# A change to a kernel

A Trainium2 kernel in raw Bass. Each change is traced through the code before it is run; then its result is given, and at the end why.

## The inputs

From the reference program:

~~~python
kernel_name = 'mk_gnn_preln_d4_gnn_r32_4327f1'
~~~

The reference program's inputs, by name, type and shape:

~~~text
x: float32 [3125, 256]
src: int32 [53125]
dst: int32 [53125]
edge_attr_16: float32 [53125, 16]
edge_weight: float32 [53125]
L0_gnn_W_prop_src: float32 [256, 8]
L0_gnn_W_attn_src: float32 [256, 8]
L0_gnn_W_attn_dst: float32 [256, 8]
L0_gnn_W_attn_edge: float32 [16, 8]
L0_gnn_bn_gamma: float32 [8]
L0_gnn_bn_beta: float32 [8]
L0_gnn_W_agg: float32 [8, 256]
L0_gnn_b_agg: float32 [256]
L0_gnn_W_apply_dst: float32 [256, 256]
L0_gnn_b_apply_dst: float32 [256]
L0_gnn_W_apply: float32 [256, 256]
L0_gnn_b_apply: float32 [256]
L1_gnn_W_w: float32 [256, 256]
L1_gnn_W_b: float32 [256]
L1_gnn_a: float32 [256]
L2_gnn_W_neigh: float32 [256, 256]
L2_gnn_W_self: float32 [256, 256]
L2_gnn_b_self: float32 [256]
L3_gnn_W_l: float32 [256, 256]
L3_gnn_b_l: float32 [256]
L3_gnn_W_r: float32 [256, 256]
L3_gnn_b_r: float32 [256]
L3_gnn_att: float32 [8, 32]
L3_gnn_bias: float32 [256]
~~~

## The kernel

This version passes the check below. Parts that the changes do not touch are left out, as marked.

~~~python
import concourse.bass as bass
from concourse import mybir
from contextlib import ExitStack
P = 128
NN = 3125
NE = 53125
D = 256
NT = -(-NN // P)
NP = NT * P
ET = -(-NE // (32 * P)) * 32
EP = ET * P
CU = 16
CI = ET // (2 * CU)
U = 8
SETS = 4
WI = ET // (SETS * U)
RU = 8
RI = ET // (2 * RU)
ACCW = NP + P
# ... lines 20 to 23 left out
XLW = D + 8
f32 = mybir.dt.float32
bf16 = mybir.dt.bfloat16
i32 = mybir.dt.int32
# ... lines 28 to 30 left out
IOA = bass.IndirectOffsetOnAxis
class Link:
    def __init__(self, eng, sem):
        self.eng, self.sem, self.n = eng, sem, 0
# ... lines 35 to 38 left out
class Env:
    pass
def bc_mid(ap, n):
# ... lines 42 to 47 stand in the diff
    g = env
    ready = g.sem("const_ready")
    loaded = g.sem("index_loaded")
    with nc.Block() as block:
        @block.gpsimd
        def _(e):
# ... lines 54 to 58 left out
            e.memset(g.ident[:, :], 0.0).then_inc(ready, 1)
# ... lines 60 to 67 left out
        def _(e):
            e.dma_start(g.X[:, :, :], A["x"].rearrange("(j p) d -> p j d", p=P)).then_inc(loaded, 16)
            e.dma_start(g.src_t[:, :], A["src_t"][:, :]).then_inc(loaded, 16)
            e.dma_start(g.dst_t[:, :], A["dst_t"][:, :]).then_inc(loaded, 16)
            e.dma_start(g.src_c[:, :], A["src_c"][:, :]).then_inc(loaded, 16)
            e.wait_ge(loaded, 64)
def stage_norm(nc, env, name, rows=None):
# ... lines 75 to 78 left out
    with ExitStack() as own:
# ... lines 80 to 82 left out
        rstd = own.enter_context(nc.sbuf_tensor(name + "_rstd", [P, NT], f32))
        shift = own.enter_context(nc.sbuf_tensor(name + "_shift", [P, NT], f32))
        with nc.Block() as block:
# ... lines 86 to 104 left out
            def _(e):
                e.wait_ge(moments, 1)
                e.activation(rstd[:, :], rstd[:, :], ACT.Sqrt).then_inc(root, 1)
                e.wait_ge(moments, 2)
                for j in range(NT):
                    e.activation(H[:, j, :], g.X[:, j, :], ACT.Relu, bias=shift[:, j:j + 1],
                                 scale=rstd[:, j:j + 1]).then_inc(h_ready, 1)
            @block.tensor
            def _(e):
                for j in range(NT):
                    e.wait_ge(h_ready, j + 1)
                    if j >= 4:
                        e.wait_ge(kept, j - 3)
                    e.transpose(g.ps[j % 4][:, 0:P], H[:, j, 0:P], g.ident[:, :])
                    e.transpose(g.ps[j % 4][:, P:D], H[:, j, P:D], g.ident[:, :]).then_inc(flipped, 1)
            if rows is not None:
                @block.sync
                def _(e):
                    e.wait_ge(h_ready, NT)
                    e.dma_start(rows.rearrange("(j p) d -> p j d", p=P), H[:, :, :]).then_inc(stored, 16)
                    e.wait_ge(stored, 16)
def stage_tables0(nc, env, A):
# ... lines 127 to 129 left out
    with ExitStack() as own:
        W = own.enter_context(nc.sbuf_tensor("t0_W", [P, 2, 24], f32))
        T = own.enter_context(nc.sbuf_tensor("t0_T", [P, NT, 16], f32))
        with nc.Block() as block:
            @block.sync
            def _(e):
                for n, name in enumerate(("L0_gnn_W_attn_src", "L0_gnn_W_prop_src", "L0_gnn_W_attn_dst")):
                    e.dma_start(W[:, :, 8 * n:8 * n + 8],
                                A[name].rearrange("(h p) m -> p h m", p=P)).then_inc(loaded, 16)
                e.wait_ge(kept, NT)
                e.dma_start(g.T0.rearrange("(j p) w -> p j w", p=P), T[:, :, :]).then_inc(stored, 16)
                e.wait_ge(stored, 16)
# ... lines 142 to 152 left out
            def _(e):
                for j in range(NT):
                    e.wait_ge(product, j + 1)
                    e.tensor_copy(T[:, j, :], g.ps[j % 4][:, 0:16])
                    e.tensor_copy(g.AD[:, j, :], g.ps[j % 4][:, 16:24]).then_inc(kept, 1)
class Narrow:
    def __init__(self, g, nc, own, name, w):
        self.idx = own.enter_context(nc.sbuf_tensor(name + "_idx", [P, 2, CU], i32))
        self.rows = own.enter_context(nc.sbuf_tensor(name + "_rows", [P, 2, CU, w], f32))
        self.landed = [g.sem(f"{name}_landed{s}") for s in range(2)]
        self.staged, self.seen = g.sem(name + "_staged"), g.sem(name + "_seen")
# ... lines 164 to 166 left out
        at = turn * (2 * CU) + s * CU
# ... lines 168 to 174 left out
        at = turn * (2 * CU) + s * CU
# ... lines 176 to 190 left out
        at = turn * (2 * CU) + s * CU
# ... lines 192 to 206 left out
def stage_rank(nc, env, A):
    g = env
    sem = g.sem
# ... lines 210 to 221 left out
    with ExitStack() as own:
        def sb(n, shape, dt=f32):
            return own.enter_context(nc.sbuf_tensor("rk_" + n, shape, dt))
# ... lines 225 to 237 left out
        run = sb("run", [P, 2, NT])
        row = sb("row", [P, 2, RU * P], i32)
        rlo = sb("rlo", [P, RU * P], i32)
        base = g.win_d[:, 0:2 * RU * NT].rearrange("p (s i c) -> p s i c", s=2, c=NT)
# ... lines 242 to 252 left out
            def _(e):
                pool_gather(e, n, g.src_c, g.T0[:, :], g.GAT)
# ... lines 255 to 414 left out
class Order:
    def __init__(self, sb, name):
        self.fm, self.fneg, self.last, self.gm = (sb(f"{name}_{x}", [P, ET]) for x in ("fm", "fneg", "last", "gm"))
        self.fmT, self.fnegT, self.gmT = (sb(f"{name}_{x}", [8, P]) for x in ("fmT", "fnegT", "gmT"))
# ... lines 419 to 441 left out
    for mask, row in ((o.fm, o.fmT), (o.fneg, o.fnegT), (o.gm, o.gmT)):
# ... lines 443 to 468 left out
def seg_softmax(e, g, link, flip, exp, w, o, S, M, V, carry, weight=None, eps=None):
# ... lines 470 to 484 left out
class Lookup:
# ... lines 486 to 490 left out
        self.row = sb(name + "_row", [P, 2, RU * P], bf16)
# ... lines 492 to 514 left out
    def vector(self, e, g, high, out):
        def prepare(k, s):
            at = bass.ds(k * (2 * RU) + s * RU, RU)
# ... lines 518 to 523 left out
        def finish(k, s):
# ... lines 525 to 537 left out
        for s in range(2):
            e.sem_inc(self.looked[s], 1)
# ... lines 540 to 547 left out
    def tensor(self, e, g):
        e.wait_ge(self.split, 1)
        with e.Fori(0, RI) as k:
            for s in range(2):
                e.wait_ge(self.hot_ready[s], k + 1)
                for i in range(RU):
                    n = self.w * NT
                    o = g.ps[s * 4 + i // self.per][:, (i % self.per) * n:(i % self.per + 1) * n]
                    for part in range(3):
                        m = e.matmul(o, lhsT=self.hot[:, s, i * P:(i + 1) * P],
# ... lines 558 to 563 stand in the diff
                                     g.sem("at_kept"))
    with ExitStack() as own:
# ... lines 566 to 569 left out
            def _(e):
                e.dma_start(attr[:, :, :], A["attr"].rearrange("g r p -> r g p")).then_inc(loaded, 16)
                e.wait_ge(zeroed, 1)
                for n in range(8):
                    e.dma_start(W[16 * n:16 * n + 16, 8 * n:8 * n + 8], A["L0_gnn_W_attn_edge"][:, :])\
                        .then_inc(loaded, 16)
            @block.vector
            def _(e):
                e.memset(W[:, :], 0.0).then_inc(zeroed, 1)
                for n in range(ET // 64 + 1):
                    m = min(64, ET - 64 * n)
                    if m > 0:
                        e.wait_ge(product, n + 1)
                        e.tensor_copy(REC[:, 64 * n:64 * n + m, 2:10],
                                      g.ps[n][:, 0:8 * m].rearrange("p (j h) -> p j h", h=8)).then_inc(kept, 1)
# ... lines 585 to 596 left out
    sem = g.sem
# ... lines 598 to 633 left out
            def _(e):
                e.wait_ge(exp_asked, 1)
                e.activation(g.PD[:, :, :], g.PD[:, :, :], ACT.Exp).then_inc(exp_done, 1)
# ... lines 637 to 673 left out
                kinds = ORDER_FLIPS + [("base", 0)] + scan_flips(8, 5)
# ... lines 675 to 684 left out
def stage_by_src(nc, env):
    g = env
    sem = g.sem
# ... lines 688 to 691 left out
    with ExitStack() as own:
        def sb(name, shape, dt=f32):
            return own.enter_context(nc.sbuf_tensor("bs_" + name, shape, dt))
# ... lines 695 to 697 left out
        tiles = sb("tiles", [P, 2, ET])
# ... lines 699 to 705 left out
            def _(e):
                e.wait_ge(stored, 16)
                for j in range(NT):
                    e.indirect_dma_start(out=g.LT[:, j, :], out_offset=None, in_=g.LSD[:, :],
                                         in_offset=IOA(ap=g.end_s[:, j:j + 1], axis=0)).then_inc(ends, 16)
                e.wait_ge(ends, 16 * NT)
# ... lines 712 to 735 left out
            def _(e):
                e.wait_ge(exp_asked, 1)
                e.activation(g.T3[:, :, :], g.T3[:, :, :], ACT.Exp).then_inc(exp_done, 1)
                e.wait_ge(exp_asked, 2)
                e.activation(g.T2[:, :, :], g.T2[:, :, :], ACT.Ln).then_inc(exp_done, 1)
# ... lines 741 to 783 left out
                def turn(m):
                    e.wait_ge(slices, 16 * (m + 1) if m else 32)
                    for i in range(4):
                        ins = e.transpose(g.ps[i][:, m * P:m * P + TQ], part[:, m, i, :], g.ident[0:TQ, 0:TQ])
                    ins.then_inc(turned, 1)
                kinds = ORDER_FLIPS + [("base", 0), ("low", 0), ("low", 1)] + scan_flips(8, 3)
# ... lines 790 to 808 left out
    sem = g.sem
# ... lines 810 to 817 left out
            def _(e):
                e.wait_ge(stored, 16)
                for j in range(NT):
                    e.indirect_dma_start(out=g.MSG[:, j, :], out_offset=None, in_=g.MSD[:, :],
                                         in_offset=IOA(ap=g.end_d[:, j:j + 1], axis=0)).then_inc(rows_in, 16)
                e.wait_ge(rows_in, 16 * NT)
            @block.scalar
            def _(e):
                e.wait_ge(root_asked, 1)
                e.activation(g.T3[:, :, :], g.T3[:, :, :], ACT.Exp).then_inc(root_done, 1)
                e.wait_ge(root_asked, 2)
                e.activation(g.PD[:, :, :], g.PD[:, :, :], ACT.Sqrt).then_inc(root_done, 1)
# ... lines 830 to 848 left out
            def _(e):
                look.load_rows(e, g.SLOW)
                e.wait_ge(summed, 1)
                e.dma_start(g.MSD.rearrange("(p j) w -> p j w", j=ET), g.T1[:, :, :]).then_inc(stored, 16)
                e.wait_ge(stored, 16)
            @block.tensor
            def _(e):
                look.tensor(e, g)
                tensor_flips(e, g, asked, answered, scan_flips(8, 1))
def stage_update0(nc, env, A):
    g = env
    sem = g.sem
    loaded, flipped, kept, linked, asked, root_done = (sem("u0_loaded"), sem("u0_flipped"), sem("u0_kept"),
                                                       sem("u0_linked"), sem("u0_ask"), sem("u0_root"))
    ready, first, act_in, turned, act_t, second, done = (sem("u0_ready"), sem("u0_first"), sem("u0_act"),
                                                         sem("u0_turned"), sem("u0_act_t"), sem("u0_second"),
                                                         sem("u0_done"))
    with ExitStack() as own:
        def sb(name, shape):
            return own.enter_context(nc.sbuf_tensor("u0_" + name, shape, f32))
        M, C = sb("M", [8, NP]), sb("C", [8, NP])
# ... lines 870 to 873 left out
        with nc.Block() as block:
# ... lines 875 to 931 left out
            def _(e):
# ... lines 933 to 938 left out
                for j in range(NT + 2):
                    if j < NT:
                        if j >= 2:
                            e.wait_ge(act_in, j - 1)
                        at = slice(j * P, (j + 1) * P)
                        e.matmul(g.ps[j % 2][:, 0:D], lhsT=M[:, at], rhs=Wa[:, :], start=True, stop=False)
                        e.matmul(g.ps[j % 2][:, 0:D], lhsT=g.HT[:, 0, at], rhs=Wd[:, 0, :], start=False, stop=False)
                        e.matmul(g.ps[j % 2][:, 0:D], lhsT=g.HT[:, 1, at], rhs=Wd[:, 1, :], start=False, stop=True)\
                            .then_inc(first, 1)
                    if 1 <= j <= NT:
# ... lines 949 to 953 left out
                        e.transpose(g.ps[2 + i % 2][:, P:D], R[:, i % 2, P:D], g.ident[:, :]).then_inc(turned, 1)
                    if j >= 2:
# ... lines 956 to 958 left out
                            e.wait_ge(done, i - 1)
                        e.matmul(g.ps[4 + i % 2][:, 0:D], lhsT=RT[:, i % 2, 0:P], rhs=Wo[:, 0, :], start=True,
# ... lines 961 to 967 stand in the diff
                                                                           "_linked", "_ready", "_stored"))
    with ExitStack() as own:
        W = own.enter_context(nc.sbuf_tensor(name + "_W", [P, 2, D], f32))
# ... lines 971 to 977 stand in the diff
                e.dma_start(b[:, :], bc_row(bias)).then_inc(loaded, 16)
                n = 2
                for q, parts in enumerate(vec):
                    for at, part in parts:
                        e.dma_start(v[:, q, at:at + part.shape[0]], bc_row(part)).then_inc(loaded, 16)
                        n += 1
                e.wait_ge(loaded, 16 * n)
                e.sem_inc(ready, 1)
                e.wait_ge(ready, 2)
                e.dma_start(table.rearrange("(j p) d -> p j d", p=P), T[:, :, 0:row]).then_inc(stored, 16)
# ... lines 988 to 999 left out
            def _(e):
                link = Link(e, linked)
                e.wait_ge(ready, 1)
                for j in range(NT):
                    e.wait_ge(product, j + 1)
                    e.tensor_tensor(T[:, j, 0:D], g.ps[j % 4][:, 0:D], b[:, :], ALU.add).then_inc(kept, 1)
                e.wait_ge(kept, NT)
                for q in range(len(vec)):
                    link(e.tensor_tensor(tmp[:, :, :], T[:, :, 0:D], bc_mid(v[:, q, :], NT), ALU.mult))
                    link(e.tensor_reduce(V[q], tmp[:, :, :].rearrange("p j (n c) -> p j n c", n=groups), AX.X,
                                         ALU.add))
# ... lines 1011 to 1017 stand in the diff
                                                    sem("e1_exp_ask"), sem("e1_exp"))
    zero_ready, zeroed, filled, expanded, soft, stored = (
        sem("e1_zero"), sem("e1_zeroed"), sem("e1_filled"), sem("e1_expanded"), sem("e1_soft"), sem("e1_stored"))
    with ExitStack() as own:
# ... lines 1022 to 1027 stand in the diff
            @block.sync
            def _(e):
                e.wait_ge(zero_ready, 1)
                e.dma_start(g.Z2.rearrange("(p j) w -> p j w", j=ET), V[:, :, :]).then_inc(zeroed, 16)
# ... lines 1032 to 1035 left out
                e.dma_start(AL.rearrange("(p j) w -> p j w", j=ET), TG[:, :, :]).then_inc(stored, 16)
                e.wait_ge(stored, 16)
            @block.gpsimd
            def _(e):
                e.wait_ge(zeroed, 16)
                for j in range(NT):
# ... lines 1042 to 1047 stand in the diff
                e.activation(TG[:, :, :], TG[:, :, :], ACT.Exp).then_inc(exp_done, 1)
            @block.vector
            def _(e):
                link = Link(e, linked)
                flip, exp = Asks(e, asked, answered), Asks(e, exp_asked, exp_done)
                link(e.memset(V[:, :, :], 0.0))
                e.sem_inc(zero_ready, 1)
# ... lines 1055 to 1058 left out
                seg_scan(e, g, link, flip, 2, False, ALU.mult, ALU.add, g.os.fm, g.os.fmT, 0.0, M, S, carry)
                link(e.tensor_tensor(TG[:, :, :], TG[:, :, :], S[:, :, :], ALU.add))
                link(e.scalar_tensor_tensor(TG[:, :, :], TG[:, :, :], 0.2, TG[:, :, :], ALU.mult, ALU.max))
                seg_softmax(e, g, link, flip, exp, 2, g.os, TG, M, V, carry)
                e.sem_inc(soft, 1)
            @block.tensor
# ... lines 1065 to 1084 stand in the diff
    landed, hot, scaled, w_in = ([sem(f"{name}_{x}{s}") for s in range(SETS)]
                                 for x in ("landed", "hot", "scaled", "w_in"))
    staged, seen, spread = sem(name + "_staged"), sem(name + "_seen"), sem(name + "_spread")
    summed, added = sem(name + "_summed"), sem(name + "_added")
    CREDIT = SETS * U
    PI = 0 if pre is None else pre.shape[1] // CREDIT
    with ExitStack() as own:
        def sb(n, shape, dt=f32):
            return own.enter_context(nc.sbuf_tensor(f"{name}_{n}", shape, dt))
        idx = sb("idx", [P, SETS, U], i32)
        G = sb("G", [P, SETS, U, row])
        if OH is None:
# ... lines 1097 to 1107 stand in the diff
            @block.gpsimd
            def _(e):
                def gather(k, first=False):
                    for s in range(SETS):
                        if not first:
                            e.wait_ge(summed, k * CREDIT + (s + 1) * U)
                        e.tensor_copy(idx[:, s, :], index[:, bass.ds(k * (SETS * U) + s * U, U)])\
                            .then_inc(staged, 1)
                        e.wait_ge(staged, (k - PI) * SETS + (s + 1))
                        e.sem_inc(seen, 1)
                        for i in range(U):
                            e.indirect_dma_start(out=G[:, s, i, :], out_offset=None, in_=table,
                                                 in_offset=IOA(ap=idx[:, s, i:i + 1], axis=0))\
                                .then_inc(landed[s], 16)
# ... lines 1122 to 1126 left out
                def _(e):
                    w_t = weights.rearrange("(t p) w -> p t w", p=P)
                    with e.Fori(0, WI) as k:
                        for s in range(SETS):
                            e.wait_ge(summed, k * CREDIT + (s + 1) * U)
                            e.dma_start(W[:, s, :, :], w_t[:, bass.ds(k * (SETS * U) + s * U, U), :])\
                                .then_inc(w_in[s], 16)
            if heads == 2:
                @block.scalar
                def _(e):
                    def turn(k, there):
                        for s in range(SETS):
# ... lines 1139 to 1141 left out
                            rows = rows_of(k, s, there)
# ... lines 1143 to 1148 left out
            if heads == 8:
                @block.scalar
                def _(e):
                    with e.Fori(0, WI) as k:
                        for s in range(SETS):
                            e.wait_ge(summed, k * CREDIT + (s + 1) * U)
                            for i in range(U):
                                ins = e.activation(OH[:, s, i, :], g.iota_row[:, :], ACT.Abs, scale=-1.0,
                                                   bias=lrel[:, bass.ds(k * CREDIT + (s * U + i), 1)])
                            ins.then_inc(spread, 1)
                            e.wait_ge(spread, k * SETS + (s + 1))
                            e.activation(OH[:, s, :, :], OH[:, s, :, :], ACT.Relu, scale=-1.0,
                                         bias=g.ones[:, 0:1]).then_inc(hot[s], 1)
            @block.vector
            def _(e):
# ... lines 1164 to 1167 left out
                def prepare(k, s, there):
                    at = bass.ds(k * CREDIT + s * U, U)
# ... lines 1170 to 1176 left out
                    else:
                        e.wait_ge(summed, k * CREDIT + (s + 1) * U)
                        e.tensor_tensor(OH[:, s, :, :], bc_mid(g.iota_row[:, :], U), bc_last(lrel[:, at], P),
                                        ALU.is_equal).then_inc(hot[s], 1)
                def turn(k, there=False, next_there=False, last=False):
                    for s in range(SETS):
# ... lines 1183 to 1186 left out
                        _, places = nc.values_load_multi_w_load_instructions(
                            base[0:1, bass.ds(k * CREDIT + s * U, U)], engines=[mybir.EngineType.DVE],
                            min_val=0, max_val=NP - 1)
                        for i in range(U):
                            t = k * CREDIT + (s * U + i)
                            e.wait_ge(summed, t + (CREDIT + 1))
                            e.wait_ge(added, t + 4)
                            w = acc[:, :, bass.ds(places[i], P)]
# ... lines 1195 to 1204 stand in the diff
            @block.tensor
            def _(e):
                for n in range(CREDIT):
                    e.sem_inc(summed, 1)
                def turn(k, there):
                    for s in range(SETS):
                        e.wait_ge(hot[s], k + 1)
                        if weights is not None:
                            e.wait_ge(scaled[s], k + 1)
                        elif not there:
                            e.wait_ge(landed[s], (k - PI) * (16 * U) + 16 * U)
# ... lines 1216 to 1222 stand in the diff
                            m.then_inc(summed, 1)
                turns(e, turn)
def stage_update1(nc, env, acc):
    g = env
    loaded, linked, turned, done = g.sem("u1_loaded"), g.sem("u1_linked"), g.sem("u1_turned"), g.sem("u1_done")
    with ExitStack() as own:
        WH = own.enter_context(nc.sbuf_tensor("u1_WH", [P, NT, D], f32))
        lone = own.enter_context(nc.sbuf_tensor("u1_lone", [P, NT], f32))
        with nc.Block() as block:
            @block.sync
            def _(e):
                e.dma_start(WH[:, :, :], g.WHD.rearrange("(j p) d -> p j d", p=P)).then_inc(loaded, 16)
# ... lines 1235 to 1253 left out
def stage_update2(nc, env, A, acc):
    g = env
    loaded, linked, product, done, added = (g.sem("u2_loaded"), g.sem("u2_linked"), g.sem("u2_product"),
                                            g.sem("u2_done"), g.sem("u2_added"))
    with ExitStack() as own:
# ... lines 1259 to 1262 left out
        with nc.Block() as block:
            @block.sync
            def _(e):
                e.dma_start(Wn[:, :, :], A["L2_gnn_W_neigh"].rearrange("(h p) m -> p h m", p=P)).then_inc(loaded, 16)
                e.dma_start(Ws[:, :, :], A["L2_gnn_W_self"].rearrange("(h p) m -> p h m", p=P)).then_inc(loaded, 16)
                e.dma_start(b[:, :], bc_row(A["L2_gnn_b_self"])).then_inc(loaded, 16)
            @block.tensor
            def _(e):
                e.wait_ge(loaded, 48)
                for j in range(NT):
                    at = slice(j * P, (j + 1) * P)
# ... lines 1274 to 1281 left out
            def _(e):
# ... lines 1283 to 1287 left out
                for j in range(NT):
                    e.wait_ge(product, j + 1)
                    e.scalar_tensor_tensor(g.X[:, j, :], g.ps[j % 2][:, 0:D], rdeg[:, j:j + 1], g.X[:, j, :],
                                           ALU.mult, ALU.add).then_inc(added, 1)
                    e.wait_ge(added, j + 1)
                    e.tensor_tensor(g.X[:, j, :], g.X[:, j, :], g.ps[2 + j % 2][:, 0:D], ALU.add).then_inc(done, 1)
def stage_border(nc, env, T):
    g = env
    zeroed, stored = g.sem("b3_zeroed"), g.sem("b3_stored")
    with nc.Block() as block:
        @block.vector
        def _(e):
            e.memset(T[:, 0, :], 0.0).then_inc(zeroed, 1)
        @block.sync
        def _(e):
# ... lines 1303 to 1309 stand in the diff
        [sem(f"s3_{x}{s}") for s in range(SETS)]
        for x in ("landed", "free", "hot", "row", "win", "sc_ready", "sc_out"))
    staged, seen, att_in = sem("s3_staged"), sem("s3_seen"), sem("s3_att")
    summed, drained, weighed = sem("s3_summed"), sem("s3_drained"), sem("s3_weighed")
    BANKS, PER = 8, SETS * U
    with ExitStack() as own:
        def sb(n, shape, dt=f32):
# ... lines 1317 to 1323 stand in the diff
        SC = sb("SC", [P, SETS, U, 8])
# ... lines 1325 to 1341 stand in the diff
                with e.Fori(0, WI) as k:
                    for s in range(SETS):
                        e.wait_ge(free[s], k + 1)
                        e.dma_start(rowb[:, s, :], bc_row(A["dst_row"][bass.ds(k * (PER * P) + s * U * P, U * P)]))\
                            .then_inc(row_in[s], 16)
                        _, places = nc.values_load_multi_w_load_instructions(
                            g.base_d[0:1, bass.ds(k * PER + s * U, U)], engines=[mybir.EngineType.SP],
                            min_val=0, max_val=NP - 1)
                        for i in range(U):
                            e.dma_start(XR[:, s, i, :], g.XRD[bass.ds(places[i], P), :]).then_inc(win_in[s], 16)
            @block.scalar
            def _(e):
                sc_t = g.SCD.rearrange("(t p) w -> p t w", p=P)
                def store(k, s):
                    e.wait_ge(sc_ready[s], k * 3 + 3)
                    e.dma_start(sc_t[:, bass.ds(k * PER + s * U, U), :], SC[:, s, :, :]).then_inc(sc_out[s], 16)
                for n in range(BANKS):
                    e.sem_inc(drained, 1)
                with e.Fori(0, WI) as k:
                    for s in range(SETS):
                        e.wait_ge(weighed, k * SETS + (s + 1))
                        for i in range(U):
                            t = k * PER + (s * U + i)
                            bank = g.ps[(s * U + i) % BANKS]
# ... lines 1366 to 1374 left out
            def _(e):
# ... lines 1376 to 1381 left out
                def finish(k, s, first):
# ... lines 1383 to 1395 left out
                    e.sem_inc(weighed, 1)
                def turn(k, first=False, last=False):
                    for s in range(SETS):
                        if s < SETS - 1:
                            one_hot(k, s + 1)
                        elif not last:
                            one_hot(k + 1, 0)
                        finish(k, s, first)
                for s in range(SETS):
                    e.sem_inc(free[s], 1)
                for s in range(2):
                    e.sem_inc(weighed, 1)
                one_hot(0, 0)
                turn(0, first=True)
                with e.Fori(1, WI - 1) as k:
                    turn(k)
# ... lines 1412 to 1429 stand in the diff
        sem("x3_loaded"), sem("x3_linked"), sem("x3_ask"), sem("x3_answer"), sem("x3_act_ask"), sem("x3_act"),
        sem("x3_soft"), sem("x3_stored"))
    with ExitStack() as own:
        def sb(n, shape):
# ... lines 1434 to 1440 stand in the diff
                e.dma_start(ew[:, :], A["ew"][:, :]).then_inc(loaded, 16)
                e.wait_ge(soft, 1)
                e.dma_start(g.WD.rearrange("(p j) w -> p j w", j=ET), S[:, :, :]).then_inc(stored, 16)
                e.wait_ge(stored, 16)
            @block.scalar
            def _(e):
                e.wait_ge(act_asked, 1)
                e.activation(lw[:, :], lw[:, :], ACT.Ln).then_inc(act_done, 1)
                e.wait_ge(act_asked, 2)
                e.activation(S[:, :, :], S[:, :, :], ACT.Exp).then_inc(act_done, 1)
# ... lines 1451 to 1461 left out
            def _(e):
                tensor_flips(e, g, asked, answered, scan_flips(8, 4))
# ... lines 1464 to 1471 left out
            def _(e):
                e.dma_start(b[:, :], bc_row(A["L3_gnn_bias"])).then_inc(loaded, 16)
                o = out.rearrange("(j p) d -> p j d", p=P)
                for n in range(5):
                    e.wait_ge(done, 5 * n + 5)
                    e.dma_start(o[:, 5 * n:5 * n + 5, :], g.X[:, 5 * n:5 * n + 5, :]).then_inc(stored, 16)
                e.wait_ge(stored, 80)
# ... lines 1479 to 1488 left out
            def _(e):
                link = Link(e, linked)
                e.wait_ge(loaded, 16)
                link(e.tensor_tensor(g.X[:, :, :], g.X[:, :, :], bc_mid(b[:, :], NT), ALU.add))
                for j in range(NT):
                    e.wait_ge(turned, j + 1)
                    e.tensor_tensor(g.X[:, j, :], g.X[:, j, :], g.ps[j % 4][:, 0:D], ALU.add).then_inc(done, 1)
def build(nc, A, out):
    with ExitStack() as stack:
        g = Env()
        def run(stage, *args):
            taken = []
            def sem(name):
                taken.append(nc.alloc_semaphore(name=name))
                return taken[-1]
            g.sem = sem
            stage(nc, g, *args)
            nc.all_engine_barrier()
            nc.clear_and_free_semaphores(taken)
            nc.all_engine_barrier()
        def sb(name, shape, dt=f32):
            return stack.enter_context(nc.sbuf_tensor(name, shape, dt))
        def dram(name, shape, dt=f32):
            return nc.dram_tensor(name, shape, dt, kind="Internal").ap()
        g.ps = [stack.enter_context(nc.psum_tensor(f"ps{i}", [P, 512], f32)) for i in range(8)]
# ... lines 1514 to 1528 stand in the diff
                                      dram("XRD", (NP + P, XLW)))
        g.Z2, g.ALD = dram("Z2", (EP, 2)), dram("ALD", (EP, 2))
# ... lines 1531 to 1542 stand in the diff
                run(stage_norm, "n0")
                run(stage_tables0, A)
                run(stage_rank, A)
                g.PD, g.T1, g.T2 = (layer0_sb(x, [P, ET, 8]) for x in ("PD", "T1", "T2"))
                with ExitStack() as own:
                    REC = own.enter_context(nc.sbuf_tensor("REC", [P, ET, NRW], f32))
                    run(stage_attr, A, REC)
                    run(stage_edges0, A, REC)
                g.T3 = layer0_sb("T3", [P, ET, 8])
                run(stage_by_src)
# ... lines 1553 to 1587 stand in the diff
    import concourse.bacc as _bacc
    from concourse import mybir as _mybir
    from concourse.bass_utils import run_bass_kernel_spmd as _run
    def edges(a, fill):
        padded = _np.full((EP,) + a.shape[1:], fill, a.dtype)
# ... lines 1593 to 1612 left out
    for name, a in laid.items():
        a = _np.ascontiguousarray(a)
        arrays[f"in_{name}_dram"] = a
        args[name] = nc.dram_tensor(f"in_{name}_dram", a.shape, _mybir.dt.from_np(a.dtype),
# ... lines 1617 to 1621 left out
~~~

## The check

Each version is built for the chip and then run in the instruction-level simulator with its race detector on. The run must end, and the outputs must be finite and agree with the reference within bounds. A version can fail by a data race, a semaphore race, a deadlock, NaN or inf, wrong values, a read of memory that it has not written, or a refusal by the build. The simulator fills memory that was never written with NaN and refuses most reads of bytes that still belong to an earlier tile. The race detector takes semaphore waits and drains, with what follows from them, as order. Queue order serves between TensorE's matmuls and transposes, except in the row-tile case below; on another engine it does not order a compute instruction's write after an earlier compute instruction's read, whatever the distance. It also counts as data races, when nothing orders them, two engines on one PSUM bank and 32-partition quadrant, reads included; two matmuls from different row tiles of one tiling mode into one bank and quadrant; and two Pool instructions in which different Q7 cores both read or both write the same 16 partitions, the cores being counted from each operand's start partition. A wait on an engine's compute instruction covers its earlier compute instructions. Most reads of SBUF or PSUM bytes last written under another tensor's name are refused, padding included.

## Change 1, to the kernel above

~~~diff
--- before.py
+++ after.py
@@ -42,6 +42,9 @@
     return ap[:, None, :].to_broadcast([ap.shape[0], n, ap.shape[1]])
 def bc_last(ap, n):
     return ap[:, :, None].to_broadcast([ap.shape[0], ap.shape[1], n])
+def one_hot_view(g):
+    return g.HT[:, :, :].rearrange("p h n -> p (h n)")[:, 0:SETS * U * P]\
+        .rearrange("p (s i f) -> p s i f", s=SETS, f=P)
 def bc_row(ap, n=P):
     return ap[None, :].to_broadcast([n, ap.shape[0]])
 def stage_constants(nc, env, A):
@@ -558,6 +561,22 @@
                                      rhs=self.parts[:, part].rearrange("p w c -> p (w c)"),
                                      start=part == 0, stop=part == 2)
                 m.then_inc(self.looked[s], 1)
+def prefetch(nc, env, own, name):
+    staged, seen, landed = (env.sem(name + x) for x in ("_pre_staged", "_pre_seen", "_pre_landed"))
+    idx = own.enter_context(nc.sbuf_tensor(name + "_pre_idx", [P, 2 * CU], i32))
+    def program(e, index, table, rows):
+        tiles = rows.shape[1]
+        for at in range(0, tiles, 2 * CU):
+            if at:
+                e.wait_ge(landed, 16 * at)
+            e.tensor_copy(idx[:, :], index[:, at:at + 2 * CU]).then_inc(staged, 1)
+            e.wait_ge(staged, at // (2 * CU) + 1)
+            e.sem_inc(seen, 1)
+            for t in range(2 * CU):
+                e.indirect_dma_start(out=rows[:, at + t, :], out_offset=None, in_=table,
+                                     in_offset=IOA(ap=idx[:, t:t + 1], axis=0)).then_inc(landed, 16)
+        e.wait_ge(landed, 16 * tiles)
+    return program
 def stage_attr(nc, env, A, REC):
     g = env
     zeroed, loaded, product, kept = (g.sem("at_zeroed"), g.sem("at_loaded"), g.sem("at_product"),
@@ -961,7 +980,7 @@
                                  stop=False)
                         e.matmul(g.ps[4 + i % 2][:, 0:D], lhsT=RT[:, i % 2, P:D], rhs=Wo[:, 1, :], start=False,
                                  stop=True).then_inc(second, 1)
-def stage_project(nc, env, A, name, weight, bias, vec, groups, scale, T, V, table, row, finish=None):
+def stage_project(nc, env, A, name, weight, bias, vec, groups, scale, T, V, table, row, pre=None):
     g = env
     sem = g.sem
     loaded, product, kept, linked, ready, stored = (sem(name + x) for x in ("_loaded", "_product", "_kept",
@@ -971,7 +990,13 @@
         b = own.enter_context(nc.sbuf_tensor(name + "_b", [P, D], f32))
         v = own.enter_context(nc.sbuf_tensor(name + "_v", [P, len(vec), D], f32))
         tmp = own.enter_context(nc.sbuf_tensor(name + "_tmp", [P, NT, D], f32))
+        if pre is not None:
+            ahead = prefetch(nc, g, own, name)
         with nc.Block() as block:
+            if pre is not None:
+                @block.gpsimd
+                def _(e):
+                    ahead(e, g.src_t, g.XLD[:, :], pre)
             @block.sync
             def _(e):
                 e.dma_start(W[:, :, :], weight.rearrange("(h p) m -> p h m", p=P)).then_inc(loaded, 16)
@@ -1011,7 +1036,7 @@
                     if scale != 1.0:
                         link(e.tensor_single_scalar(V[q], V[q], scale, ALU.mult))
                 e.sem_inc(ready, 1)
-def stage_edges1(nc, env, SN, TN, AL):
+def stage_edges1(nc, env, SN, TN, AL, pre):
     g = env
     sem = g.sem
     linked, asked, answered, exp_asked, exp_done = (sem("e1_linked"), sem("e1_ask"), sem("e1_answer"),
@@ -1022,6 +1047,7 @@
         def sb(name, shape, dt=f32):
             return own.enter_context(nc.sbuf_tensor("e1_" + name, shape, dt))
         look = Lookup(g, sb, "lk1", 2)
+        ahead = prefetch(nc, g, own, "e1")
         S, M, V, TG = (sb(x, [P, ET, 2]) for x in ("S", "M", "V", "TG"))
         carry = sb("carry", [P, 8])
         with nc.Block() as block:
@@ -1042,6 +1068,7 @@
                     e.indirect_dma_start(out=g.Z2[:, :], out_offset=IOA(ap=g.put_s[:, j:j + 1], axis=0),
                                          in_=SN[:, j, :], in_offset=None, bounds_check=EP - 1,
                                          oob_is_err=False).then_inc(filled, 16)
+                ahead(e, g.dsts_t, g.WHD[:, :], pre)
             @block.scalar
             def _(e):
                 e.wait_ge(exp_asked, 1)
@@ -1065,20 +1092,6 @@
             def _(e):
                 look.tensor(e, g)
                 tensor_flips(e, g, asked, answered, scan_flips(2, 5))
-def prefetch(e, g, name, nc, own, index, table, rows):
-    staged, landed = g.sem(name + "_pre_staged"), g.sem(name + "_pre_landed")
-    seen = g.sem(name + "_pre_seen")
-    tiles = rows.shape[1]
-    idx = own.enter_context(nc.sbuf_tensor(name + "_pre_idx", [P, tiles], i32))
-    def program():
-        e.tensor_copy(idx[:, :], index[:, 0:tiles]).then_inc(staged, 1)
-        e.wait_ge(staged, 1)
-        e.sem_inc(seen, 1)
-        for t in range(tiles):
-            e.indirect_dma_start(out=rows[:, t, :], out_offset=None, in_=table,
-                                 in_offset=IOA(ap=idx[:, t:t + 1], axis=0)).then_inc(landed, 16)
-        e.wait_ge(landed, 16 * tiles)
-    return program
 def stage_aggregate(nc, env, name, table, row, index, lrel, base, acc, weights=None, heads=0, pre=None, OH=None):
     g = env
     sem = g.sem
@@ -1097,11 +1110,10 @@
             OH = sb("OH", [P, SETS, U, P])
         W = sb("W", [P, SETS, U, max(heads, 1)])
         def rows_of(k, s, there):
-            return pre[:, bass.ds(k * CREDIT + s * U, U), :] if there else G[:, s, :, :]
+            return pre[:, k * CREDIT + s * U:k * CREDIT + (s + 1) * U, :] if there else G[:, s, :, :]
         def turns(e, turn):
-            if PI:
-                with e.Fori(0, PI) as k:
-                    turn(k, True)
+            for k in range(PI):
+                turn(k, True)
             with e.Fori(PI, WI) as k:
                 turn(k, False)
         with nc.Block() as block:
@@ -1195,10 +1207,8 @@
                             e.tensor_tensor(w, w, g.ps[i % 4][:, 0:D].rearrange("p (h n) -> p h n", h=2), ALU.add)\
                                 .then_inc(added, 1)
                 prepare(0, 0, PI > 0)
-                if PI:
-                    with e.Fori(0, PI - 1) as k:
-                        turn(k, True, True)
-                    turn(PI - 1, True, False)
+                for k in range(PI):
+                    turn(k, True, k < PI - 1)
                 with e.Fori(PI, WI - 1) as k:
                     turn(k)
                 turn(WI - 1, last=True)
@@ -1216,7 +1226,8 @@
                         rows = rows_of(k, s, there)
                         for i in range(U):
                             t = k * (SETS * U) + (s * U + i)
-                            e.wait_ge(added, t + 1)
+                            if not there or t >= 4:
+                                e.wait_ge(added, t + 1)
                             for h in range(2):
                                 m = e.matmul(g.ps[i % 4][:, h * P:(h + 1) * P], lhsT=rows[:, i, h * P:(h + 1) * P],
                                              rhs=OH[:, s, i, :], start=True, stop=True)
@@ -1303,7 +1314,7 @@
             e.wait_ge(zeroed, 1)
             e.dma_start(g.XRD[NP:NP + P, :], T[:, 0, :]).then_inc(stored, 16)
             e.wait_ge(stored, 16)
-def stage_scores3(nc, env, A):
+def stage_scores3(nc, env, A, pre):
     g = env
     sem = g.sem
     landed, free, hot, row_in, win_in, sc_ready, sc_out = (
@@ -1317,7 +1328,7 @@
             return own.enter_context(nc.sbuf_tensor("s3_" + n, shape, dt))
         idx = sb("idx", [P, SETS, U], i32)
         G, XR = sb("G", [P, SETS, U, XLW]), sb("XR", [P, SETS, U, XLW])
-        rowb, OT = sb("rowb", [P, SETS, U * P], i32), sb("OT", [P, SETS, U, P])
+        rowb, OT = sb("rowb", [P, SETS, U * P], i32), one_hot_view(g)
         R = sb("R", [P, 2, U, D])
         L = sb("L", [P, 2, U, 8])
         att = sb("att", [P, D])
@@ -1325,17 +1336,21 @@
         with nc.Block() as block:
             @block.gpsimd
             def _(e):
-                with e.Fori(0, WI) as k:
+                def gather(k, first=False):
                     for s in range(SETS):
-                        e.wait_ge(free[s], k + 1)
+                        if not first:
+                            e.wait_ge(free[s], k + 1)
                         e.tensor_copy(idx[:, s, :], g.src_t[:, bass.ds(k * PER + s * U, U)])\
                             .then_inc(staged, 1)
-                        e.wait_ge(staged, k * SETS + (s + 1))
+                        e.wait_ge(staged, (k - 1) * SETS + (s + 1))
                         e.sem_inc(seen, 1)
                         for i in range(U):
                             e.indirect_dma_start(out=G[:, s, i, :], out_offset=None, in_=g.XLD[:, :],
                                                  in_offset=IOA(ap=idx[:, s, i:i + 1], axis=0))\
                                 .then_inc(landed[s], 16)
+                gather(1, first=True)
+                with e.Fori(2, WI) as k:
+                    gather(k)
             @block.sync
             def _(e):
                 e.dma_start(att[:, :], bc_row(A["L3_gnn_att"].rearrange("h c -> (h c)"))).then_inc(att_in, 16)
@@ -1412,18 +1427,23 @@
                 turn(WI - 1, last=True)
             @block.tensor
             def _(e):
-                with e.Fori(0, WI) as k:
+                def turn(k, there=False):
                     for s in range(SETS):
                         e.wait_ge(hot[s], k + 1)
                         e.wait_ge(win_in[s], k * (16 * U) + 16 * U)
-                        e.wait_ge(landed[s], k * (16 * U) + 16 * U)
+                        if not there:
+                            e.wait_ge(landed[s], (k - 1) * (16 * U) + 16 * U)
+                        rows = pre[:, s * U:(s + 1) * U, :] if there else G[:, s, :, :]
                         for i in range(U):
                             bank = g.ps[(s * U + i) % BANKS]
                             e.wait_ge(drained, k * PER + (s * U + i + 1))
                             e.matmul(bank[:, 0:XLW], lhsT=OT[:, s, i, :], rhs=XR[:, s, i, :], start=True, stop=False)
-                            e.matmul(bank[:, 0:XLW], lhsT=g.ident[:, :], rhs=G[:, s, i, :], start=False, stop=True)\
+                            e.matmul(bank[:, 0:XLW], lhsT=g.ident[:, :], rhs=rows[:, i, :], start=False, stop=True)\
                                 .then_inc(summed, 1)
-def stage_softmax3(nc, env, A):
+                turn(0, True)
+                with e.Fori(1, WI) as k:
+                    turn(k)
+def stage_softmax3(nc, env, A, pre):
     g = env
     sem = g.sem
     loaded, linked, asked, answered, act_asked, act_done, soft, stored = (
@@ -1434,7 +1454,11 @@
             return own.enter_context(nc.sbuf_tensor("x3_" + n, shape, f32))
         S, M, V = (sb(x, [P, ET, 8]) for x in ("S", "M", "V"))
         ew, lw, carry = sb("ew", [P, ET]), sb("lw", [P, ET]), sb("carry", [P, 8])
+        ahead = prefetch(nc, g, own, "x3")
         with nc.Block() as block:
+            @block.gpsimd
+            def _(e):
+                ahead(e, g.src_t, g.XLD[:, :], pre)
             @block.sync
             def _(e):
                 e.dma_start(S[:, :, :], g.SCD.rearrange("(p j) w -> p j w", j=ET)).then_inc(loaded, 16)
@@ -1514,15 +1538,14 @@
         g.iota_row, g.iota_p, g.ones = sb("iota_row", [P, P]), sb("iota_p", [P, 1]), sb("ones", [P, P])
         g.ident, g.before, g.after = sb("ident", [P, P]), sb("before", [P, P]), sb("after", [P, P])
         g.X, g.HT = sb("X", [P, NT, D]), sb("HT", [P, 2, NP])
-        g.src_t, g.dst_t, g.src_c = (sb(x, [P, ET], i32) for x in ("src_t_sb", "dst_t_sb", "src_c_sb"))
+        g.src_t = sb("src_t_sb", [P, ET], i32)
         g.deg_s, g.deg_d, g.start_s, g.start_d = (sb(x, [P, NT]) for x in ("deg_s", "deg_d", "start_s", "start_d"))
         g.T0, g.RKF = dram("T0", (NP, 16)), dram("RKF", (EP,), i32)
-        g.rank_c, g.dsts_c, g.dsts_t = (sb(x, [P, ET], i32) for x in ("rank_c", "dsts_c", "dsts_t"))
-        g.lrel_d, g.lrel_s, g.win_d = (sb(x, [P, ET]) for x in ("lrel_d", "lrel_s", "win_d"))
-        g.base_d, g.base_s = sb("base_d", [1, ET], i32), sb("base_s", [1, ET], i32)
+        g.lrel_d, g.win_d = sb("lrel_d", [P, ET]), sb("win_d", [P, ET])
+        g.base_d = sb("base_d", [1, ET], i32)
         g.put_d, g.put_s, g.end_d, g.end_s = (sb(x, [P, NT], i32) for x in ("put_d", "put_s", "end_d", "end_s"))
         g.flip_in, g.flip_ex = sb("flip_in", [P, 8]), sb("flip_ex", [8, P + 2])
-        g.od, g.os = Order(sb, "od"), Order(sb, "os")
+        g.od = Order(sb, "od")
         g.MSG = sb("MSG", [P, NT, 8])
         g.Z8, g.RECD, g.KEYD = dram("Z8", (EP, 8)), dram("RECD", (EP + 2, NRW)), dram("KEYD", (2, EP))
         g.WHD, g.H2D, g.XLD, g.XRD = (dram("WHD", (NP, D)), dram("H2D", (NP, D)), dram("XLD", (NP, XLW)),
@@ -1531,12 +1554,18 @@
         g.SLOW, g.DLOW, g.LSD = dram("SLOW", (EP,), bf16), dram("DLOW", (EP,), bf16), dram("LSD", (EP, 8))
         g.SCD, g.WD = dram("SCD", (EP, 8)), dram("WD", (EP, 8))
         g.MSD = dram("MSD", (EP, 8))
-        with ExitStack() as lookups:
-            g.shi_c, g.dhi_s = (lookups.enter_context(nc.sbuf_tensor(x, [P, ET], f32)) for x in ("shi_c", "dhi_s"))
-            g.LT = lookups.enter_context(nc.sbuf_tensor("LT", [P, NT, 8], f32))
+        with ExitStack() as by_src:
+            def by_src_sb(name, shape, dt=f32):
+                return by_src.enter_context(nc.sbuf_tensor(name, shape, dt))
+            g.os = Order(by_src_sb, "os")
+            g.lrel_s, g.dhi_s = by_src_sb("lrel_s", [P, ET]), by_src_sb("dhi_s", [P, ET])
+            g.dsts_t, g.base_s = by_src_sb("dsts_t", [P, ET], i32), by_src_sb("base_s", [1, ET], i32)
             with ExitStack() as layer0:
                 def layer0_sb(name, shape, dt=f32):
                     return layer0.enter_context(nc.sbuf_tensor(name, shape, dt))
+                g.dst_t, g.src_c, g.rank_c, g.dsts_c = (layer0_sb(x, [P, ET], i32)
+                                                        for x in ("dst_t_sb", "src_c_sb", "rank_c", "dsts_c"))
+                g.shi_c, g.LT = layer0_sb("shi_c", [P, ET]), layer0_sb("LT", [P, NT, 8])
                 g.AD = layer0.enter_context(nc.sbuf_tensor("AD", [P, NT, 8], f32))
                 g.GAT = layer0.enter_context(nc.sbuf_tensor("GAT", [P, ET, 16], f32))
                 run(stage_constants, A)
@@ -1553,35 +1582,42 @@
                 run(stage_messages0)
             run(stage_update0, A)
             run(stage_norm, "n1")
-            SN, TN = lookups.enter_context(nc.sbuf_tensor("SN", [P, NT, 2], f32)), \
-                lookups.enter_context(nc.sbuf_tensor("TN", [P, NT, 2], f32))
+            SN, TN = by_src.enter_context(nc.sbuf_tensor("SN", [P, NT, 2], f32)), \
+                by_src.enter_context(nc.sbuf_tensor("TN", [P, NT, 2], f32))
             with ExitStack() as own:
                 T = own.enter_context(nc.sbuf_tensor("T_wh", [P, NT, D], f32))
                 a = A["L1_gnn_a"]
                 run(stage_project, A, "p1", A["L1_gnn_W_w"], A["L1_gnn_W_b"],
                               [[(0, a[0:P]), (P, a[0:P])], [(0, a[P:D]), (P, a[P:D])]], 2, 1.0, T,
                               [SN[:, :, :], TN[:, :, :]], g.WHD[:, :], D)
-            run(stage_edges1, SN, TN, g.ALD)
+            pre = by_src.enter_context(nc.sbuf_tensor("pre1", [P, 64, D], f32))
+            run(stage_edges1, SN, TN, g.ALD, pre)
+            acc = by_src.enter_context(nc.sbuf_tensor("acc1", [P, 2, ACCW], f32))
+            run(stage_aggregate, "a1", g.WHD[:, :], D, g.dsts_t, g.lrel_s, g.base_s, acc, g.ALD, 2, pre,
+                one_hot_view(g))
+            run(stage_update1, acc)
         with ExitStack() as own:
-            acc = own.enter_context(nc.sbuf_tensor("acc12", [P, 2, ACCW], f32))
-            run(stage_aggregate, "a1", g.WHD[:, :], D, g.dsts_t, g.lrel_s, g.base_s, acc, g.ALD, 2)
-            run(stage_update1, acc)
+            acc = own.enter_context(nc.sbuf_tensor("acc2", [P, 2, ACCW], f32))
             run(stage_norm, "n2", g.H2D)
             run(stage_aggregate, "a2", g.H2D[:, :], D, g.src_t, g.lrel_d, g.base_d, acc)
             run(stage_update2, A, acc)
         run(stage_norm, "n3")
         att = A["L3_gnn_att"].rearrange("h c -> (h c)")
-        with ExitStack() as own:
+        with ExitStack() as scores:
+          pre = scores.enter_context(nc.sbuf_tensor("pre_scores", [P, SETS * U, XLW], f32))
+          with ExitStack() as own:
             T = own.enter_context(nc.sbuf_tensor("T_xl", [P, NT, XLW], f32))
             run(stage_project, A, "p3l", A["L3_gnn_W_l"], A["L3_gnn_b_l"], [[(0, att)]], 8, 0.2, T,
                           [T[:, :, D:XLW]], g.XLD[:, :], XLW)
             run(stage_project, A, "p3r", A["L3_gnn_W_r"], A["L3_gnn_b_r"], [[(0, att)]], 8, 0.2, T,
-                          [T[:, :, D:XLW]], g.XRD[0:NP, :], XLW)
+                          [T[:, :, D:XLW]], g.XRD[0:NP, :], XLW, pre)
             run(stage_border, T)
-        run(stage_scores3, A)
-        run(stage_softmax3, A)
+          run(stage_scores3, A, pre)
+        pre = sb("pre3", [P, 64, XLW])
+        run(stage_softmax3, A, pre)
         acc = sb("acc3", [P, 2, ACCW])
-        run(stage_aggregate, "a3", g.XLD[:, :], XLW, g.src_t, g.lrel_d, g.base_d, acc, g.WD, 8)
+        run(stage_aggregate, "a3", g.XLD[:, :], XLW, g.src_t, g.lrel_d, g.base_d, acc, g.WD, 8, pre,
+            one_hot_view(g))
         run(stage_output, A, acc, out)
 def kernel(**inputs):
     import numpy as _np
~~~

### Trace

1. The hunks, in order.
 - `one_hot_view(g)`: views the first 4096 of the 6400 f32 columns of `g.HT` as [P,4,8,128].
 - `prefetch`: rewritten as a factory with three semaphores, an `idx` of [P,32] i32, and chunks of 32 tiles.
 - `stage_project`: `finish` becomes `pre`; a Pool block gathers `XLD` rows by `src_t`.
 - `stage_edges1`: Pool gathers `WHD` rows by `dsts_t` into `pre` after the `Z2` scatters.
 - `stage_aggregate`: Python loops replace `Fori` for the first PI turns; tensor skips `added` for prefetched t < 4.
 - `stage_scores3`: `OT` moves into `HT`; turn 0 reads `pre`; Pool starts at k=1.
 - `stage_softmax3`: Pool gathers 64 `XLD` tiles.
 - `build`: many tensors move to shorter lifetimes; `pre1`, `pre_scores`, `pre3`, `acc1` and `acc2` are allocated.

2. Constants. NT = 25, NP = 3200, ET = 416, EP = 53248, WI = 13, CREDIT = 32, XLW = 264, ACCW = 3328. With 64 prefetched tiles PI = 2; with `pre` None PI = 0.

3. `prefetch` by hand, tiles = 64. At at=0 there is no wait; Pool copies `index[:, 0:32]` into `idx`, `staged` reaches 1, and `wait_ge(staged, 1)` orders the copy before the 32 DMAs. At at=32, does the second copy overwrite offsets still being read? `e.wait_ge(landed, 16 * at)` asks 512 = 32×16, every increment issued so far, so all 32 DMAs have finished. `staged` then reaches 2 and the wait is 32//32+1 = 2. The end waits 1024. The Trainium skill's DMA page warns that a partial count on a shared semaphore proves little; here each wait takes the full count of everything in flight. With 32 tiles there is one chunk and a wait of 512.

4. Table sources. `WHD` is stored by p1 and `XLD` by p3l, each an earlier stage; `run` puts `nc.all_engine_barrier()` between stages. In p3r the store goes to `XRD` while Pool reads `XLD`, a different tensor. The wait after the table store stands in lines left out that the change does not alter. Row widths match: `pre1` is D wide as `WHD`, and the other two are XLW wide.

5. New Pool work beside other engines. In edges1 the `Z2` scatters read `SN` and `put_s`; the prefetch touches `idx`, `dsts_t` and `pre`. No bytes are shared. In p3r and softmax3 the Pool bytes are again private, and the completed rows are read only after a barrier.

6. The view on `HT`. Does any stage still need `HT` when one-hots overwrite it? n1 fills it and p1 consumes it; a1 overwrites it afterwards, and n2 fills it anew. a2 passes no `OH`, so update2 may still read `HT`. n3 fills it, p3l and p3r consume it, then scores3 and a3 overwrite it. All these writes bear the tensor name `HT`, with f32 as before, and 4096 ≤ 6400 keeps the view in bounds. Each set is written before its matmul through `hot[s]`.

7. Aggregate, Pool side. `gather` skips waits when `first`; the call lines are left out, but its staged count `(k - PI) * SETS + (s + 1)` matches a start at PI. At k=3, s=0 the wait is summed ≥ 104: 32 credits + 72 matmuls, thus through t=71, the last tile of set 0 in turn 2. G and `idx` of set 0 are then finished with.

8. Aggregate, tensor side. Turn 0 takes `pre[:, 0:8, :]`, turn 1 set 3 takes 56:64, exactly the end. k is a Python int whenever `there` is true, including `prepare(k+1, 0, next_there)`, so the slices are legal. Turn 1 passes next_there = False and turn 2 begins on G. Turn 2, with weights, waits `scaled[s] >= k+1`.

9. Is dropping `added` for t = 0..3 a PSUM hazard? Those tiles use banks 0 to 3 for the first time in the stage, after a barrier. Tile 4 returns to bank 0 and waits added ≥ 5. Vector's own wait `added, t + 4` shows four initial credits, so 5 means the add of tile 0 has finished. Vector reads bank 0 for t=0 only after summed ≥ 33, which is 32 credits plus that matmul. Closed.

10. Does the a2 path change? PI = 0 makes both Python loops empty, and `not there` keeps every `added` wait.

11. Scores3. Pool k=1 first: G and idx are fresh, so the missing `free` wait guards nothing. At k=2 it waits free[s] ≥ 3, one credit and two releases, so turn 1 of that set is done. `staged` at k=1 waits s+1, at k=2 it waits 4+s+1. Tensor turn 0 reads `pre[:, s*8:(s+1)*8, :]`, then turn 1 waits landed ≥ 128 and turn 12 waits 1536; Pool's 12 gathers of 8 give 12·128 = 1536. `win_in`, `hot` and `drained` remain.

12. Space, bytes per partition. Globals: iotas and masks 2564, X and HT 51200, src_t 1664, degrees 400, lrel_d and win_d 3328, base_d 1664, put/end 400, flips 552, od 8192, MSG 800; total 70764. by_src: os 8192, four of 1664 = 6656, SN/TN 400; running 86012. a1 adds pre1 65536, acc1 26624, idx 128, G 32768, W 256: 211324. The limit is about 208 KiB. Rounding each small tensor to 32 bytes would cost about 330, so about 1300 remain. Scores3 totals 207596 and a3 199916. The code before had scores3 at 210028 by the same sum, so a load close to this already fits.

13. Lifetimes. `dst_t`, `src_c`, `rank_c`, `dsts_c`, `shi_c` and `LT` now end with layer0. The printed reads of `src_c` and `LT` are in stage_rank and stage_by_src, both inside. `lrel_s`, `base_s` and `dsts_t` are read in a1, and `dsts_t` in edges1 too, inside by_src; a2 and a3 use `lrel_d`, `base_d` and `src_t`, scores3 `base_d` and `src_t`, still global. Any later use would lie in lines left out; no printed line has one. The removed `finish` has no printed use in stage_project either.

14. Weighing. No certain fault appears. The tightest points are the a1 space with about 1.3 KiB spare and the reuse of `HT`, whose safety rests on `nc.all_engine_barrier()` and on n2 refilling it. The riskiest new access is the second `idx` copy, closed by `e.wait_ge(landed, 16 * at)`. The forecast is a pass, with a space refusal or an unseen late reader as the remaining doubt.

Verdict before the run: it passes the check (chance of passing: 80 in 100).

### Result

The version passed the check.

## Why change 1 passed

A near version was refused by the build:

~~~text
AssertionError: ran out of SBUF while allocating tensor a1_G (dt.float32[128, 4, 8, 256]); need 32768B, have 27552B (base=201792, top=229344)
  line 1593, in build: run(stage_aggregate, "a1", g.WHD[:, :], D, g.dsts_t, g.lrel_s, g.base_s, acc, g.ALD, 2, pre,
  line 1531, in run: stage(nc, g, *args)
  line 1108, in stage_aggregate: G = sb("G", [P, SETS, U, row])
  line 1106, in sb: return own.enter_context(nc.sbuf_tensor(f"{name}_{n}", shape, dt))
~~~

From that version to this one (the hunks that bear on the fault; 5 others are left out):

~~~diff
--- before.py
+++ after.py
@@ -1541,13 +1539,12 @@
         g.ident, g.before, g.after = sb("ident", [P, P]), sb("before", [P, P]), sb("after", [P, P])
         g.X, g.HT = sb("X", [P, NT, D]), sb("HT", [P, 2, NP])
-        g.src_t, g.dst_t, g.src_c = (sb(x, [P, ET], i32) for x in ("src_t_sb", "dst_t_sb", "src_c_sb"))
+        g.src_t = sb("src_t_sb", [P, ET], i32)
         g.deg_s, g.deg_d, g.start_s, g.start_d = (sb(x, [P, NT]) for x in ("deg_s", "deg_d", "start_s", "start_d"))
         g.T0, g.RKF = dram("T0", (NP, 16)), dram("RKF", (EP,), i32)
-        g.rank_c, g.dsts_c, g.dsts_t = (sb(x, [P, ET], i32) for x in ("rank_c", "dsts_c", "dsts_t"))
-        g.lrel_d, g.lrel_s, g.win_d = (sb(x, [P, ET]) for x in ("lrel_d", "lrel_s", "win_d"))
-        g.base_d, g.base_s = sb("base_d", [1, ET], i32), sb("base_s", [1, ET], i32)
+        g.lrel_d, g.win_d = sb("lrel_d", [P, ET]), sb("win_d", [P, ET])
+        g.base_d = sb("base_d", [1, ET], i32)
         g.put_d, g.put_s, g.end_d, g.end_s = (sb(x, [P, NT], i32) for x in ("put_d", "put_s", "end_d", "end_s"))
         g.flip_in, g.flip_ex = sb("flip_in", [P, 8]), sb("flip_ex", [8, P + 2])
-        g.od, g.os = Order(sb, "od"), Order(sb, "os")
+        g.od = Order(sb, "od")
         g.MSG = sb("MSG", [P, NT, 8])
         g.Z8, g.RECD, g.KEYD = dram("Z8", (EP, 8)), dram("RECD", (EP + 2, NRW)), dram("KEYD", (2, EP))
@@ -1558,9 +1555,15 @@
         g.SCD, g.WD = dram("SCD", (EP, 8)), dram("WD", (EP, 8))
         g.MSD = dram("MSD", (EP, 8))
-        with ExitStack() as lookups:
-            g.dhi_s = lookups.enter_context(nc.sbuf_tensor("dhi_s", [P, ET], f32))
+        with ExitStack() as by_src:
+            def by_src_sb(name, shape, dt=f32):
+                return by_src.enter_context(nc.sbuf_tensor(name, shape, dt))
+            g.os = Order(by_src_sb, "os")
+            g.lrel_s, g.dhi_s = by_src_sb("lrel_s", [P, ET]), by_src_sb("dhi_s", [P, ET])
+            g.dsts_t, g.base_s = by_src_sb("dsts_t", [P, ET], i32), by_src_sb("base_s", [1, ET], i32)
             with ExitStack() as layer0:
                 def layer0_sb(name, shape, dt=f32):
                     return layer0.enter_context(nc.sbuf_tensor(name, shape, dt))
+                g.dst_t, g.src_c, g.rank_c, g.dsts_c = (layer0_sb(x, [P, ET], i32)
+                                                        for x in ("dst_t_sb", "src_c_sb", "rank_c", "dsts_c"))
                 g.shi_c, g.LT = layer0_sb("shi_c", [P, ET]), layer0_sb("LT", [P, NT, 8])
                 g.AD = layer0.enter_context(nc.sbuf_tensor("AD", [P, NT, 8], f32))
~~~

The space at a1 was the likeliest break. The near version's message gives `base=201792, top=229344` at `a1_G`: 27552 B free against 32768, so 5216 B short. That version still had `dst_t`, `src_c`, `rank_c` and `dsts_c` as whole-kernel tensors, 416×4 = 1664 B per partition each, dead weight in a1.

This version allocates the four with `layer0_sb`, and that stack closes before `stage_update0`. This frees 6656 B: the base becomes 195136, `a1_G` ends at 227904, `W` takes 256, and 1184 B remain. `os`, `lrel_s`, `dsts_t` and `base_s` move to `by_src`, where `dhi_s` also goes from `lookups`. That stack is still open at a1, so they free nothing there; the first four help the later stages.

The deciding rule is the allocator's limit, from the message. The reuse of `HT` as one-hot storage holds because stages end with `nc.all_engine_barrier()` and n2 and n3 refill `HT` before its next readers. The `idx` chunks hold by `e.wait_ge(landed, 16 * at)`, the full count of all DMAs issued.

The five hunks left out are not shown, and the near version stopped at the space, so what they alone prevent is not run.

On a chip. No chip run of this version is shown, and a pass in the simulator leaves that open.

The trace in hindsight. The forecast was right. Step 12 decided it: its net limit agrees with the message if about 16 KiB sits below the tensors, as the Trainium skill's 208 KiB usable suggests (likely: 195136 − 178300 = 16836). Its one false figure is "about 1300 remain": by the message 1184 do. Its other sums recount, 70764, 86012, 211324, 207596 and 199916 among them. Two smaller slips change nothing: the "72 matmuls" of step 7 are 72 tiles of two matmuls each, with one increment per tile, and the printed use of `LT` that step 13 calls a read is a write, `out=g.LT[:, j, :]`.

Steps 4, 7, 8, 9 and 13 lean on left-out lines: the wait after the table store, the first `gather` call, the look-ahead `prepare` call, Vector's four credits, and late readers of moved tensors. The pass settles, for the simulator, the space refusal and the unseen late reader that step 14 kept open.

To carry over. When a change adds large SBUF tensors and moves others to shorter lifetimes, add up the fullest stage in bytes, and count as freed only those tensors whose stack has closed before that stage.
